# A change to a kernel

A Trainium2 kernel in raw Bass. Each change is traced through the code before it is run; then its result is given, and at the end why.

## The inputs

From the reference program:

~~~python
kernel_name = 'mk_adaln_d1_jaxref_r4_b2f533'
~~~

The reference program's inputs, by name, type and shape:

~~~text
L0_attn_x: float32 [8, 512, 256]
L0_attn_Wq: float32 [256, 256]
L0_attn_bq: float32 [256]
L0_attn_Wk: float32 [256, 256]
L0_attn_bk: float32 [256]
L0_attn_Wv: float32 [256, 256]
L0_attn_bv: float32 [256]
L0_attn_Wo: float32 [256, 256]
L0_attn_bo: float32 [256]
L0_attn_token_positions: int32 [512]
L0_ffn_switch_w: float32 [256, 8]
L0_ffn_switch_b: float32 [8]
L0_ffn_w1: float32 [8, 256, 1024]
L0_ffn_b1: float32 [8, 1024]
L0_ffn_w2: float32 [8, 1024, 256]
L0_ffn_b2: float32 [8, 256]
L0_c: float32 [8, 256]
L0_wmod: float32 [256, 1536]
~~~

## The kernel

This version passes the check below. Parts that the changes do not touch are left out, as marked.

~~~python
import concourse.bass as bass
from concourse import mybir
from contextlib import ExitStack, nullcontext
from math import prod
F32 = mybir.dt.float32
F16 = mybir.dt.float16
BF16 = mybir.dt.bfloat16
I32 = mybir.dt.int32
ALU = mybir.AluOpType
ACT = mybir.ActivationFunctionType
AX = mybir.AxisListType
B, S, D = 8, 512, 256
H = 16
DK = D // H
P = 128
QT = S // P
NT = B * QT
KC = D // P
E, F = 8, 1024
# ... lines 20 to 22 left out
G = H // HG
NU = B * G
# ... lines 25 to 27 left out
SCALE = 1.0 / DK ** 0.5
LN_EPS = 1e-5
ADA_MIN = 0.25
LEAD = 5
# ... lines 32 to 43 left out
EXP_UPTO = [1 + max(i for i, s in enumerate(EXP_SHOTS) if s[0] == kb) for kb in range(QT)]
P_AT = [HG * sum(S - P * k for k in range(kb)) for kb in range(QT + 1)]
# ... lines 46 to 49 left out
def build(nc, x, wq, bq, wk, bk, wv, bv, wo, bo, switch_w, switch_b, w1, b1, w2, b2, c, wmod,
          rope_cos, rope_sin, out):
    with ExitStack() as whole:
        sems = {}
        def sem(name):
            if name not in sems:
# ... lines 56 to 62 stand in the diff
        mod_t = sb("mod_t", [P, 6 * KC, B])
        ident = sb("ident", [P, P])
        ident16 = sb("ident16", [P, P], F16)
        attention_part(nc, sem, x, wq, bq, wk, bk, wv, bv, wo, bo, c, wmod, rope_cos, rope_sin,
                       row_dram, gates_dram, mod_t, ident, ident16)
# ... lines 68 to 83 left out
def attention_part(nc, sem, x, wq, bq, wk, bk, wv, bv, wo, bo, c, wmod, rope_cos, rope_sin,
                   row_dram, gates_dram, mod_t, ident, ident16):
    with ExitStack() as ctx:
        def sb(name, shape, dt=F32):
            return ctx.enter_context(nc.sbuf_tensor(name, shape, dt))
# ... lines 89 to 93 left out
        xr = sb("xr", [P, 2, QT, D])
# ... lines 95 to 100 left out
        h_t = sb("h_t", [P, KC, P])
        rot_a = sb("rot_a", [P, 2 * D])
        rot_b = sb("rot_b", [P, 2 * D])
        rot = sb("rot", [P, 2 * D])
        q_aug = sb("q_aug", [P, 2, QT, H * HW], F16)
        k_aug = sb("k_aug", [P, H * HW], F16)
        q_t = sb("q_t", [P, 2, H // 2, S], F16)
        k_t = sb("k_t", [P, 2, H // 2, S], F16)
        v_sb = sb("v_sb", [P, 2, QT, H, 32])
        prob = sb("prob", [P, 2, P_AT[QT]])
# ... lines 111 to 113 left out
        att = sb("att", [P, 2, QT, D])
        att_t = sb("att_t", [P, KC, P])
        gated = sb("gated", [P, D])
        w_qkv = sb("w_qkv", [P, KC, 3 * D])
        w_o = sb("w_o", [P, KC, D])
# ... lines 119 to 126 stand in the diff
        ps_max, ps_sc = bank_pair("ps_max"), bank_pair("ps_sc")
        ps_pv, ps_nd = bank("ps_pv"), bank("ps_nd")
        nat = prob[:, 0, 0:3 * KC * D].rearrange("p (w c i) -> p w c i", w=3, c=KC)
        nat_o = prob[:, 1, 0:KC * D].rearrange("p (c i) -> p c i", c=KC)
        wmod_sb = prob[:, 0, 1536:1536 + KC * 6 * D].rearrange("p (c n) -> p c n", c=KC)
        c_sb = prob[0:B, 1, 512:512 + D]
# ... lines 133 to 144 stand in the diff
        xr_loaded = [sem("xr_loaded0"), sem("xr_loaded1")]
# ... lines 146 to 163 stand in the diff
        max_ps, max_done, negmax_done = sem("max_ps"), sem("max_done"), sem("negmax_done")
        shift_ps, shift_kept = sem("shift_ps"), sem("shift_kept")
        sc_ps, exp_done, masked = sem("sc_ps"), sem("exp_done"), sem("masked")
        pv_ps, u_kept, den_ps = sem("pv_ps"), sem("u_kept"), sem("den_ps")
        recip_done, att_done = sem("recip_done"), sem("att_done")
        o_ps, gated_done, x1_done = sem("o_ps"), sem("gated_done"), sem("x1_done")
        block = ctx.enter_context(nc.Block())
        def place(n):
            return (n // QT) % 2, n % QT
        def lead_banks(T):
            return (ps_b[:, :], ps_a[:, :]) if T % 2 == (LEAD - 1) % 2 else (ps_sc[:, 1, :], ps_sc[:, 0, :])
        @block.sync
# ... lines 176 to 199 stand in the diff
            def store_x1(b):
                sp.wait_ge(x1_done, QT * (b + 1))
                sp.dma_start(x1_v[b], xr[:, b % 2, :, :]).then_inc(x1_stored[b % 2], 16)
            def load_xr(b):
                sp.wait_ge(x1_stored[b % 2], 16 * (b // 2))
                sp.dma_start(xr[:, b % 2, :, :], x_v[b]).then_inc(xr_loaded[b % 2], 16)
            sp.dma_start(row_dram[:, AT_GATE:AT_GATE + D].rearrange("(b s) d -> b s d", b=B),
                         gates_dram[1].rearrange("(b d) -> b d", b=B)[:, None, :].to_broadcast([B, S, D])).then_inc(gate_rows_saved, 16)
            load_xs(2)
            for b in range(2, B):
                if b + 1 < B:
# ... lines 211 to 213 left out
            for b in range(B - 2, B):
                store_x1(b)
            for half in range(2):
                sp.wait_ge(x1_stored[half], 16 * (B // 2))
            sp.wait_ge(gate_rows_saved, 16)
        @block.gpsimd
        def _(pool):
            nc.gpsimd.memset(ident[:, :], 0.0).then_inc(idents_done, 1)
            nc.gpsimd.memset(ident16[:, :], 0.0).then_inc(idents_done, 1)
            pool.wait_ge(idents_done, 2)
# ... lines 224 to 230 stand in the diff
            nc.gpsimd.memset(k_aug[:, :].rearrange("p (h w) -> p h w", w=HW)[:, :, 3 * DK:3 * DK + 1], 1.0).then_inc(consts_done, 1)
            nc.gpsimd.memset(k_aug[:, :].rearrange("p (h w) -> p h w", w=HW)[:, :, 3 * DK + 1:HW], 0.0).then_inc(consts_done, 1)
# ... lines 233 to 239 stand in the diff
            def rotate(T):
                par, t = place(T)
# ... lines 242 to 260 stand in the diff
                    nc.gpsimd.affine_select(out=tri_w[half, side, :], in_=tri_w[half, side, :], compare_op=ALU.not_equal, fill=1.0,
# ... lines 262 to 268 stand in the diff
                                        pattern=[[0, 2], [0, HW]], channel_multiplier=-1).then_inc(consts_done, 1)
                for side, cols, fill in ((0, slice(0, P), 0.0), (1, slice(0, HW), 1.0), (1, slice(HW, P), 0.0)):
# ... lines 271 to 277 stand in the diff
                    rstd_of(T + 2)
            for U in range(NU):
                T = U + LEAD
                clear_future(U, 0)
                if T < NT:
                    rotate(T)
# ... lines 284 to 291 stand in the diff
            pe.wait_ge(idents_done, 4)
            def weight_transposes(w, ps):
                for ic in range(KC):
                    for oc in range(KC):
                        last = nc.tensor.transpose(ps[:, (ic * KC + oc) * P:(ic * KC + oc + 1) * P],
                                                   w[:, oc, ic * P:(ic + 1) * P], ident[:, :])
                last.then_inc(wt_ps, 1)
            def modulation(first_part, ps):
                for n in range(2 * KC):
                    at = first_part * D + n * P
                    for k in range(KC):
                        last = mm(ps[:, n * B:(n + 1) * B], wmod_sb[:, k, at:at + P], c_t[:, k, :],
                                  start=(n == 0 and k == 0), stop=(k == KC - 1), skip_group_check=True)
                last.then_inc(mod_ps, 1)
            def raw_gates(ps):
                for n, part in enumerate((2, 5)):
                    for k in range(KC):
                        last = mm(ps[0:B, n * D:(n + 1) * D], c_t[:, k, :], wmod_sb[:, k, part * D:(part + 1) * D],
                                  start=(n == 0 and k == 0), stop=(k == KC - 1), skip_group_check=True)
                last.then_inc(gates_ps, 1)
            pe.wait_ge(silu_done, 1)
            for k in range(KC):
                last = nc.tensor.transpose(ps_b[:, k * B:(k + 1) * B], c_silu[:, k * P:(k + 1) * P], ident[0:B, 0:B])
            last.then_inc(ct_ps, 1)
            pe.wait_ge(w_loaded, 48)
            for n, ps in enumerate((ps_sc[:, 0, :], ps_sc[:, 1, :], ps_max[:, 0, :])):
                weight_transposes(nat[:, n, :, :], ps)
# ... lines 319 to 321 left out
            def x_transposes(T, ps, divided=0):
                pe.wait_ge(xhat_done, T + 1)
                ge(pe, att_done, divided)
                for k in range(KC):
                    last = nc.tensor.transpose(ps[:, k * P:(k + 1) * P], xhat[:, k * P:(k + 1) * P], ident[:, :])
                last.then_inc(xt_ps, 1)
            def project_qk(T, k, ps, kept_before):
# ... lines 329 to 343 stand in the diff
                pe.wait_ge(hi_done, 2 * T + 2)
                pe.wait_ge(lo_done, 2 * T + 2)
                pe.wait_ge(row_cleared, T + 1)
                for m in range(H // 2):
                    last = nc.tensor.transpose(ps.bitcast(F16)[:, m * P:(m + 1) * P],
                                               q_aug[:, par, t, m * P:(m + 1) * P], ident16[:, :])
                last.then_inc(aug_ps, 1)
            def k_transposes(T, ps):
                pe.wait_ge(v_kept, T + 1)
                for m in range(H // 2):
                    last = nc.tensor.transpose(ps.bitcast(F16)[:, m * P:(m + 1) * P],
                                               k_aug[:, m * P:(m + 1) * P], ident16[:, :])
                last.then_inc(aug_ps, 1)
            def max_scores(V, s):
                par, g = place(V)
# ... lines 359 to 364 left out
                for m in range(n):
                    pair = 2 * g + first + m
                    for j in range(2):
                        rows = slice(HW * j, HW * (j + 1))
                        mm(ps_max[:, j, m * L:(m + 1) * L], q_t[rows, par, pair, qt * P:(qt + 1) * P],
                           k_t[rows, par, pair, 0:L], start=(m == 0), stop=False, skip_group_check=True)
                for side in range(2):
                    for j in range(2):
                        rows = slice(HW * j, HW * (j + 1))
                        at = L - P + HW * side
                        o = ps_max[:, j, 0:n * L].rearrange("p (m l) -> p m l", m=n)[:, :, at:at + HW]
                        last = mm(o, tri_w[rows, side, :], tri[rows, 0:n, :], start=False, stop=(side == 1),
                                  skip_group_check=True)
                last.then_inc(max_ps, 1)
            def shift_rows(V):
                par, g = place(V)
# ... lines 381 to 388 left out
            def scores(U, s):
                par, g = place(U)
# ... lines 391 to 396 left out
                for m in range(n):
                    pair = 2 * g + first + m
                    for j in range(2):
                        rows = slice(HW * j, HW * (j + 1))
                        last = mm(ps_sc[:, j, m * L:(m + 1) * L], k_t[rows, par, pair, kb * P:(kb + 1) * P],
                                  q_t[rows, par, pair, kb * P:S], start=(m == 0), stop=(m == n - 1),
                                  skip_group_check=True)
                last.then_inc(sc_ps, 1)
            def weigh(U, kb):
                par, g = place(U)
                pe.wait_ge(masked, QT * U + kb + 1)
                L = S - P * kb
                p_kb = prob[:, U % 2, P_AT[kb]:P_AT[kb + 1]].rearrange("p (j m q) -> p j m q", j=2, m=2)
                for m in range(2):
                    for j in range(2):
                        col = 2 * m + j
                        last = mm(ps_pv[32 * col:32 * col + 32, kb * P:S], v_sb[:, par, kb, HG * g + col, :],
                                  p_kb[:, j, m, :], start=(kb == 0), stop=(kb == QT - 1), skip_group_check=True)
# ... lines 415 to 425 left out
            def att_transposes(X, units):
                par, t = place(X)
                pe.wait_ge(att_done, units)
                ge(pe, x1_done, X)
                for k in range(KC):
                    last = nc.tensor.transpose(ps_nd[:, k * P:(k + 1) * P], att[:, par, t, k * P:(k + 1) * P], ident[:, :])
                last.then_inc(att_tp, 1)
# ... lines 433 to 445 stand in the diff
                for k in range(KC):
                    project_qk(T, k, ps_q, T - 1)
                project_v(T, ps_v, T - 1)
                if T + 1 < LEAD:
                    x_transposes(T + 1, ps_pv)
                if T == 0:
                    pe.wait_ge(wo_loaded, 16)
                    weight_transposes(nat_o, ps_max[:, 1, :])
                if T == 1:
# ... lines 455 to 460 stand in the diff
                    k_transposes(T - 1, ps_v)
# ... lines 462 to 468 stand in the diff
            for U in range(NU):
                T, V, X = U + LEAD, U + 1, U - QT
                for s in range(NSHOT):
                    if V < NU:
# ... lines 473 to 485 left out
                    if s == 4:
                        if X >= 0:
                            att_transposes(X, U)
                        weigh(U, 1)
                    if s == 5:
                        if X >= 0:
                            project_out(X)
# ... lines 493 to 498 left out
                        if V < NU:
                            shift_rows(V)
            weigh(NU - 1, 3)
            tokens_first(NU - 1)
            for X in range(NT - QT, NT):
                att_transposes(X, NU)
                project_out(X)
        @block.scalar
        def _(act):
            act.wait_ge(c_loaded, 16)
            nc.scalar.activation(c_exp, c_sb, ACT.Exp, scale=-1.0).then_inc(c_exp_done, 1)
            for n, ps in enumerate((ps_sc[:, 0, :], ps_sc[:, 1, :], ps_max[:, 0, :])):
                act.wait_ge(wt_ps, n + 1)
                nc.scalar.activation(w_qkv[:, :, n * D:(n + 1) * D], ps.rearrange("p (i o) -> p i o", i=KC),
                                     ACT.Copy).then_inc(wt_kept, 1)
            def keep_v(T, ps, after_unit=None):
                par, t = place(T)
# ... lines 516 to 518 left out
                nc.scalar.activation(v_sb[:, par, t, :, 0:DK], ps[:, 0:D].rearrange("p (h d) -> p h d", h=H),
                                     ACT.Copy).then_inc(v_kept, 1)
            def hi_parts(T):
                par, t = place(T)
                act.wait_ge(rot_done, T + 1)
                r = rot[:, :].rearrange("p (w h d) -> p w h d", w=2, h=H)
                q_v = q_aug[:, par, t, :].rearrange("p (h w) -> p h w", w=HW)[:, :, 0:4 * DK]
                q_v = q_v.rearrange("p h (a d) -> p h a d", d=2 * DK)[:, :, :, 0:DK]
                k_v = k_aug[:, :].rearrange("p (h w) -> p h w", w=HW)[:, :, 0:2 * DK].rearrange("p h (a d) -> p h a d", a=2)
                for w, v in ((0, q_v), (1, k_v)):
                    nc.scalar.activation(v, r[:, w, :, None, :].to_broadcast([P, H, 2, DK]), ACT.Copy).then_inc(hi_done, 1)
            def keep_kt(T, ps):
                par, t = place(T)
                act.wait_ge(aug_ps, 2 * T + 2)
                nc.scalar.activation(k_t[:, par, :, t * P:(t + 1) * P],
                                     ps.bitcast(F16).rearrange("p (m q) -> p m q", q=P), ACT.Copy).then_inc(kt_kept, 1)
            def keep_att(X):
                act.wait_ge(att_tp, X + 1)
                nc.scalar.activation(att_t[:, :, :].rearrange("p k m -> p (k m)"), ps_nd[:, 0:KC * P], ACT.Copy).then_inc(att_kept, 1)
            def keep_shift(V):
                par, g = place(V)
# ... lines 540 to 542 left out
            def exps(U, s):
# ... lines 544 to 546 left out
                p_kb = prob[:, U % 2, P_AT[kb]:P_AT[kb + 1]].rearrange("p (j mq) -> p j mq", j=2)
# ... lines 548 to 552 left out
            for T in range(LEAD):
                keep_v(T, lead_banks(T)[1])
                if T == 0:
                    act.wait_ge(wt_ps, 4)
                    nc.scalar.activation(w_o[:, :, :], ps_max[:, 1, :].rearrange("p (i o) -> p i o", i=KC), ACT.Copy).then_inc(wt_kept, 1)
# ... lines 558 to 561 left out
            act.wait_ge(gates_saved, 16)
            keep_shift(0)
            for U in range(NU):
                T, V, X = U + LEAD, U + 1, U - QT
                for s in range(NSHOT):
# ... lines 567 to 572 left out
                    if s == 4 and X >= 0:
                        keep_att(X)
                if T < NT:
                    keep_kt(T, ps_a[:, :])
                if V < NU:
                    keep_shift(V)
            keep_u(NU - 1)
            for X in range(NT - QT, NT):
                keep_att(X)
        @block.vector
        def _(dve):
            done = [0]
            def link(ins):
                done[0] += 1
                ins.then_inc(setup_chain, 1)
                dve.wait_ge(setup_chain, done[0])
            one_plus = mod_s[:, 0, :]
            dve.wait_ge(c_exp_done, 1)
# ... lines 591 to 602 stand in the diff
                nc.vector.tensor_copy(mod_t[:, at:at + KC, :], ps[:, 0:KC * B].rearrange("p (n b) -> p n b", b=B)).then_inc(mod_kept, 1)
                nc.vector.tensor_scalar(mod_t[:, at + KC:at + 2 * KC, :], ps[:, KC * B:2 * KC * B].rearrange("p (n b) -> p n b", b=B),
                                        1.0, None, ALU.add).then_inc(mod_kept, 1)
            def keep_gates():
                dve.wait_ge(gates_ps, 1)
                link(nc.vector.tensor_copy(mod_r, ps_nd[0:B, :].rearrange("p (g d) -> p g d", g=2)))
                link(nc.vector.tensor_scalar(mod_s, mod_r, 0.0, 2.0, ALU.is_ge, ALU.mult))
# ... lines 610 to 617 stand in the diff
                    dve.wait_ge(xs_loaded[par], 16 * (T // (2 * QT) + 1))
                nc.vector.bn_stats(bn[:, :], xs[:, par, t, :]).then_inc(stats_done, 1)
                dve.wait_ge(stats_done, T + 1)
                nc.vector.bn_aggr(mean_var[:, :], bn[:, :]).then_inc(mv_done, 1)
                dve.wait_ge(mv_done, T + 1)
                nc.vector.tensor_scalar(var_eps[:, :], mean_var[:, 1:2], LN_EPS, None, ALU.add).then_inc(var_done, 1)
            def normalise(T):
                par, t = place(T)
                dve.wait_ge(rstd_done, T + 1)
                nc.vector.tensor_scalar(xhat[:, :], xs[:, par, t, :], mean_var[:, 0:1], rstd[:, :],
                                        ALU.subtract, ALU.mult).then_inc(xhat_done, 1)
            def modulate(T, ps):
                b = T // QT
                dve.wait_ge(xt_ps, T + 1)
                for k in range(KC):
                    nc.vector.tensor_scalar(h_t[:, k, :], ps[:, k * P:(k + 1) * P],
                                            mod_t[:, KC + k, b:b + 1], mod_t[:, k, b:b + 1],
                                            ALU.mult, ALU.add).then_inc(ht_done, 1)
            def rope(T, ps):
                t = T % QT
                dve.wait_ge(qk_ps, T + 1)
                qk = ps.rearrange("p (h d) -> p h d", d=DK)
                nc.vector.tensor_tensor(rot_a[:, :].rearrange("p (h d) -> p h d", d=DK), qk,
                                        cos_t[:, t, None, :].to_broadcast([P, 2 * H, DK]), ALU.mult).then_inc(rope_done, 1)
                qk2 = ps.rearrange("p (h d two) -> p h d two", two=2, d=DK // 2)
                b2 = rot_b[:, :].rearrange("p (h d two) -> p h d two", two=2, d=DK // 2)
                s2 = sin_t[:, t, :].rearrange("p (d two) -> p d two", two=2)
                for e in range(2):
                    nc.vector.tensor_tensor(b2[:, :, :, e], qk2[:, :, :, 1 - e],
                                            s2[:, None, :, e].to_broadcast([P, 2 * H, DK // 2]), ALU.mult).then_inc(rope_done, 1)
            def lo_parts(T):
                par, t = place(T)
                dve.wait_ge(hi_done, 2 * T + 2)
                r = rot[:, :].rearrange("p (w h d) -> p w h d", w=2, h=H)
                q_v = q_aug[:, par, t, :].rearrange("p (h w) -> p h w", w=HW)
                k_v = k_aug[:, :].rearrange("p (h w) -> p h w", w=HW)
                nc.vector.tensor_tensor(q_v[:, :, DK:2 * DK], r[:, 0], q_v[:, :, 0:DK], ALU.subtract).then_inc(lo_done, 1)
                nc.vector.tensor_tensor(k_v[:, :, 2 * DK:3 * DK], r[:, 1], k_v[:, :, 0:DK], ALU.subtract).then_inc(lo_done, 1)
            def keep_qt(T, ps):
                par, t = place(T)
                dve.wait_ge(aug_ps, 2 * T + 1)
                nc.vector.tensor_copy(q_t[:, par, :, t * P:(t + 1) * P],
                                      ps.bitcast(F16).rearrange("p (m q) -> p m q", q=P)).then_inc(qt_kept, 1)
            def maxima(V, s):
# ... lines 662 to 665 left out
                nc.vector.tensor_reduce(dst, ps_max[:, :, 0:n * L].rearrange("p j (m l) -> p j m l", m=n),
                                        AX.X, ALU.max).then_inc(max_done, 1)
            def negated(V):
                par, g = place(V)
                dve.wait_ge(max_done, NSHOT * V + NSHOT)
                q_v = q_aug[:, par, :, :].rearrange("p t (h w) -> p t h w", w=HW)
                nc.vector.tensor_scalar(q_v[:, :, HG * g:HG * (g + 1), 3 * DK], row_max[:, V % 2, :, :],
                                        -1.0, None, ALU.mult).then_inc(negmax_done, 1)
            def divide(W):
                par, g = place(W)
                dve.wait_ge(den_ps, W + 1)
                sums = ps_nd[:, :].rearrange("p (t c d) -> p t c d", t=QT, c=HG)
                nc.vector.reciprocal(recip[:, :, :], sums[:, :, :, DK]).then_inc(recip_done, 1)
                dve.wait_ge(recip_done, W + 1)
                nc.vector.tensor_tensor(att[:, par, :, HG * DK * g:HG * DK * (g + 1)].rearrange("p t (c d) -> p t c d", c=HG),
                                        sums[:, :, :, 0:DK], recip[:, :, :, None].to_broadcast([P, QT, HG, DK]),
                                        ALU.mult).then_inc(att_done, 1)
            def residual(X):
                par, t = place(X)
                if t == 0:
                    dve.wait_ge(xr_loaded[par], 16 * (X // (2 * QT) + 1))
# ... lines 687 to 692 stand in the diff
            nc.vector.tensor_copy(c_t, ps_b[:, 0:KC * B].rearrange("p (c b) -> p c b", c=KC)).then_inc(ct_kept, 1)
            normalise(0)
            keep_modulation(0, ps_nd, 1)
            dve.wait_ge(mod_kept, 2)
            dve.wait_ge(rope_loaded, 32)
            modulate(0, ps_pv)
            statistics(1)
            normalise(1)
            for T in range(LEAD):
# ... lines 702 to 704 left out
                if T + 2 <= LEAD:
                    statistics(T + 2)
                if T:
                    keep_qt(T - 1, lead_banks(T - 1)[0])
                if T + 2 <= LEAD:
# ... lines 710 to 715 stand in the diff
            keep_qt(LEAD - 1, ps_b[:, :])
            modulate(LEAD, ps_nd)
# ... lines 718 to 724 stand in the diff
                    if V < NU:
                        maxima(V, s)
                    if s == 0 and X > 0:
                        residual(X - 1)
                    if s == 1 and T < NT:
# ... lines 730 to 739 left out
                if V < NU:
# ... lines 741 to 745 left out
            residual(NU - 1 - QT)
            divide(NU - 1)
            for X in range(NT - QT, NT):
                residual(X)
def route_part(nc, sem, row_dram, w1, b1, w2, b2, switch_w, switch_b, logits, mod_t, ident,
               w1_hi, w1_lo, w2_hi, w2_lo, b1_t, b2_parts, token, tile_e, slots, fetch):
    with ExitStack() as ctx:
        def sb(name, shape, dt=F32):
            return ctx.enter_context(nc.sbuf_tensor(name, shape, dt))
# ... lines 755 to 765 left out
        h_t = sb("h_t2", [P, 2, KC, S])
# ... lines 767 to 790 left out
        in_row = h_t[:, :, :, :].rearrange("p a c s -> p (a c s)").bitcast(F16)[:, 0:NT * P].rearrange("p (t r) -> p t r", r=P)
        spare = x1[:, :, :, :].rearrange("p a t d -> p (a t d)").bitcast(F16)
        in_tile = spare[:, 0:NT * NSLOT_T].rearrange("p (t j) -> p t j", j=NSLOT_T)
        parts = spare[:, NT * NSLOT_T:3 * NT * NSLOT_T].rearrange("p (t a j) -> p t a j", a=2, j=NSLOT_T)
        BR = E * D // P
        b2_f, b2_rest, b2_s = sb("b2_f", [BR, P]), sb("b2_rest", [BR, P]), sb("b2_s", [BR, 3, P], BF16)
# ... lines 797 to 817 left out
        def batches(eng, step):
            for u in range(2):
                step(0, u)
            with eng.Fori(1, B // 2 - 1) as i:
                for u in range(2):
                    step(i, u)
            for u in range(2):
                step(B // 2 - 1, u)
        def last(i):
            return isinstance(i, int) and i == B // 2 - 1
# ... lines 828 to 844 left out
        def _(sp):
# ... lines 846 to 849 left out
            sp.dma_start(sw_b[:, :], switch_b.partition_broadcast(P)).then_inc(small_in, 16)
# ... lines 851 to 873 left out
            store_rows(B - 1, 1)
            for c in (2, 3):
                next_chunk(B // 2 - 1, c)
            sp.wait_ge(gate_done, 1)
            sp.dma_start(row_dram[:, AT_P:AT_P + 1].rearrange("(t p) o -> p (t o)", p=P), gate_p,
                         allow_slow_non_contiguous=True).then_inc(gate_saved, 16)
# ... lines 880 to 884 left out
            for u in range(2):
                sp.wait_ge(rows_stored[u], 16 * (B // 2))
        @block.gpsimd
        def _(pool):
# ... lines 889 to 894 left out
            def low_half(e, c, scaled_before):
                pool.wait_ge(raw_scaled[c], scaled_before + 1)
                nc.gpsimd.tensor_tensor(chunk(w1_lo, w2_lo, e, c), staged(c), chunk(w1_hi, w2_hi, e, c),
                                        ALU.subtract).then_inc(w_lo_done[c], 1)
# ... lines 899 to 919 left out
            for u in range(2):
                pool.wait_ge(rows_stored[u], 16 * (B // 2))
# ... lines 922 to 928 left out
        def _(pe):
            mm = nc.tensor.matmul
# ... lines 931 to 938 left out
            def step(i, u):
                b = 2 * i + u
                pe.wait_ge(ht_done, KC * b + KC)
                for t in range(QT):
                    for k in range(KC):
                        at = (t % 2) * D + k * P
                        done = nc.tensor.transpose(ps_row[t // 2][:, at:at + P], h_t[:, u, k, t * P:(t + 1) * P], ident[:, :])
# ... lines 946 to 950 left out
                for t in range(QT):
                    for k in range(KC):
                        done = mm(ps_logit[:, t * E:(t + 1) * E], h_t[:, u, k, t * P:(t + 1) * P], sw[:, k, :],
                                  start=(t == 0 and k == 0), stop=(k == KC - 1), skip_group_check=True)
# ... lines 955 to 961 left out
            mm(ps_rank[:, 0:NT * E], ahead[:, :], flat, start=True, stop=True)
            mm(ps_rank[:, NT * E:2 * NT * E], ones[:, :], flat, start=False, stop=True, skip_group_check=True).then_inc(rank_ps, 1)
            pe.wait_ge(tables_done, 3)
            for T in range(NT):
                done = mm(ps_token[:, 0:2 * NSLOT_T], in_row[:, T, :], parts[:, T, :, :].rearrange("p a j -> p (a j)"),
# ... lines 967 to 999 left out
        def _(dve):
            def statistics(b, par, load_count):
# ... lines 1002 to 1010 left out
                nc.vector.tensor_scalar(var_eps[:, :], mean_var[:, :, 1], LN_EPS, None, ALU.add).then_inc(var, 1)
            def low_rows(b, par):
                for q in range(2):
                    dve.wait_ge(hi_done, 2 * b + q + 1)
                    pair = rows[:, par, 2 * q:2 * q + 2, :]
                    nc.vector.tensor_tensor(pair[:, :, D:2 * D], ps_row[q][:, :].rearrange("p (t d) -> p t d", t=2),
                                            pair[:, :, 0:D], ALU.subtract).then_inc(lo_done, 1)
            def low_half(e, c):
                dve.wait_ge(w_hi_done[c], e + 1)
                nc.vector.scalar_tensor_tensor(out=chunk(w1_lo, w2_lo, e, c), in0=staged(c), scalar=W_SCALE,
                                               in1=chunk(w1_hi, w2_hi, e, c), op0=ALU.mult,
                                               op1=ALU.subtract).then_inc(w_lo_done[c], 1)
            def step(i, u):
                b = 2 * i + u
                dve.wait_ge(rs, b + 1)
                for t in range(QT):
                    nc.vector.tensor_scalar(xhat[:, t, :], x1[:, u, t, :], mean_var[:, t, 0:1], rstd[:, t:t + 1],
                                            ALU.subtract, ALU.mult).then_inc(xh, 1)
# ... lines 1029 to 1035 left out
                for k in range(KC):
                    nc.vector.tensor_scalar(h_t[:, u, k, :], ps_xt[k][:, :],
                                            mod_t[:, 4 * KC + k, bass.ds(b, 1)], mod_t[:, 3 * KC + k, bass.ds(b, 1)],
                                            ALU.mult, ALU.add).then_inc(ht_done, 1)
# ... lines 1040 to 1043 left out
            nc.vector.tensor_tensor(b2_rest[:, :], b2_f[:, :], b2_s[:, 0, :], ALU.subtract).then_inc(b2_mid, 1)
# ... lines 1045 to 1047 left out
            nc.vector.tensor_tensor(b2_f[:, :], b2_rest[:, :], b2_s[:, 1, :], ALU.subtract).then_inc(b2_mid, 1)
# ... lines 1049 to 1051 left out
            low_rows(B - 1, 1)
            low_half(B // 2 - 1, 2)
            done = [0]
            def link(ins):
                done[0] += 1
                ins.then_inc(chain, 1)
                dve.wait_ge(chain, done[0])
            tt, ts, red = nc.vector.tensor_tensor, nc.vector.tensor_scalar, nc.vector.tensor_reduce
            dve.wait_ge(logit_kept, B)
            dve.wait_ge(small_in, 48)
            dve.wait_ge(iotas, 10)
            link(tt(logits[:, :, :], logits[:, :, :], sw_b[:, None, :].to_broadcast([P, NT, E]), ALU.add))
            link(red(top, logits[:, :, :], AX.X, ALU.max))
            top_b = top[:, :, None].to_broadcast([P, NT, E])
            tt(shifted, logits[:, :, :], top_b, ALU.subtract).then_inc(shifted_done, 1)
            link(tt(onehot, logits[:, :, :], top_b, ALU.is_equal))
            link(tt(cum_a, onehot, iota_e, ALU.mult))
            link(red(first, cum_a, AX.X, ALU.min))
            ins = tt(onehot, iota_e, first[:, :, None].to_broadcast([P, NT, E]), ALU.is_equal)
            ins.then_inc(onehot_done, 1)
            dve.wait_ge(exp_done, 1)
            link(red(denom, tmp, AX.X, ALU.add))
            link(nc.vector.reciprocal(prob_max, denom))
            ts(gate_p, prob_max, 1.0 / W_SCALE, None, ALU.mult).then_inc(gate_done, 1)
# ... lines 1076 to 1078 left out
            link(tt(within, within, cum_a, ALU.subtract))
            a, b2_ = cum_a, cum_b
            step = 1
            while step < NT:
                nc.vector.tensor_copy(b2_[:, 0:step, :], a[:, 0:step, :]).then_inc(chain, 1)
                done[0] += 1
                link(tt(b2_[:, step:NT, :], a[:, step:NT, :], a[:, 0:NT - step, :], ALU.add))
                a, b2_ = b2_, a
                step *= 2
            link(tt(jcmp[:, :, :], iota_j[:, None, :].to_broadcast([P, E, NT]),
                    a[:, NT - 1, :, None].to_broadcast([P, E, NT]), ALU.is_lt))
            link(red(tiles_of, jcmp[:, :, :], AX.X, ALU.add))
            ta, tb = tiles_of, tiles_a
            step = 1
            while step < E:
                nc.vector.tensor_copy(tb[:, 0:step], ta[:, 0:step]).then_inc(chain, 1)
                done[0] += 1
                link(tt(tb[:, step:E], ta[:, step:E], ta[:, 0:E - step], ALU.add))
                ta, tb = tb, (tiles_b if ta is tiles_of else ta)
                step *= 2
            link(tt(start_of, ta, tiles_of, ALU.subtract))
            link(ts(start_of, start_of, float(P), None, ALU.mult))
            link(tt(ecmp[:, :, :], iota_i[:, :, None].to_broadcast([P, NSLOT_T, E]), ta[:, None, :].to_broadcast([P, NSLOT_T, E]), ALU.is_ge))
            link(red(expert_f, ecmp[:, :, :], AX.X, ALU.add))
# ... lines 1103 to 1116 left out
            tt(parts[:, :, 0, :], in_tile, tile_no[:, :, None].to_broadcast([P, NT, NSLOT_T]), ALU.mult).then_inc(tables_done, 1)
            ts(parts[:, :, 1, :], in_tile, iota_p[:, :], None, ALU.mult).then_inc(tables_done, 1)
# ... lines 1119 to 1123 left out
            ts(token[:, :], token_f, -float(P), None, ALU.add).then_inc(slots_found, 1)
            for c in (1, 3):
                low_half(E - 1, c)
def expert_part(nc, sem, ident16, w1_hi, w1_lo, w2_hi, w2_lo, b1_t, b2_parts, token, tile_e,
                slots, of_slots, fetch, out):
    with ExitStack() as ctx:
        def sb(name, shape, dt=F32):
            return ctx.enter_context(nc.sbuf_tensor(name, shape, dt))
# ... lines 1132 to 1168 left out
        def _(pe):
            mm = nc.tensor.matmul
# ... lines 1171 to 1247 left out
        def _(dve):
            def halves(j):
                for q in range(2):
# ... lines 1251 to 1255 left out
                    nc.vector.tensor_tensor(hid_lo[:, j % 2, sl, :], hid[:, j % 2, sl, :], hid_hi[:, j % 2, sl, :],
                                            ALU.subtract).then_inc(lo_done, 1)
            def keep_y(j):
                dve.wait_ge(y_ps, j + 1)
                ge(dve, y_stored[j % 2], 16 * (j // 2))
                nc.vector.scalar_tensor_tensor(out=y[:, j % 2, :], in0=ps_y[j % 2][:, 0:D], scalar=slots[:, j % NB, AT_P:AT_P + 1],
                                               in1=slots[:, j % NB, AT_GATE:AT_GATE + D], op0=ALU.mult, op1=ALU.mult).then_inc(gated, 1)
                dve.wait_ge(gated, j + 1)
                nc.vector.tensor_tensor(y[:, j % 2, :], y[:, j % 2, :], slots[:, j % NB, AT_X1:AT_X1 + D],
                                        ALU.add).then_inc(y_kept, 1)
# ... lines 1266 to 1294 left out
~~~

## The check

Each version is built for the chip and then run in the instruction-level simulator with its race detector on. The run must end, and the outputs must be finite and agree with the reference within bounds. A version can fail by a data race, a semaphore race, a deadlock, NaN or inf, wrong values, a read of memory that it has not written, or a refusal by the build. The simulator fills memory that was never written with NaN and refuses most reads of bytes that still belong to an earlier tile.

## Change 1, to the kernel above

~~~diff
--- before.py
+++ after.py
@@ -56,7 +56,7 @@
                 sems[name] = whole.enter_context(nc.semaphore(name))
             return sems[name]
         row_dram = nc.dram_tensor("row_dram", [B * S, ROW], F32, kind="Internal").ap()
-        gates_dram = nc.dram_tensor("gates_dram", [2, B * D], F32, kind="Internal").ap()
+        gates_dram = nc.dram_tensor("gates_dram", [3, B * D], F32, kind="Internal").ap()
         def sb(name, shape, dt=F32):
             return whole.enter_context(nc.sbuf_tensor(name, shape, dt))
         logits = sb("logits", [P, NT, E])
@@ -119,8 +119,11 @@
         gate_a = sb("gate_a", [P, B, D])
         cos_t = sb("cos_t", [P, QT, DK])
         sin_t = sb("sin_t", [P, QT, DK])
-        bias3 = sb("bias3", [3, 4 * D], BF16)
-        ones3 = sb("ones3", [3, P], BF16)
+        bias_qk = sb("bias_qk", [P, 2 * D])
+        rot_bias = sb("rot_bias", [P, QT, 2 * D])
+        bv_t = sb("bv_t", [P, KC])
+        bv_all = sb("bv_all", [P, KC, B])
+        gated_bias = sb("gated_bias", [P, B, D])
         tri_w = sb("tri_w", [P, 2, P], BF16)
         tri = sb("tri", [P, 2, HW], BF16)
         ps_a, ps_b = bank("ps_a"), bank("ps_b")
@@ -133,12 +136,11 @@
         c_exp = prob[0:B, 1, 768:768 + D]
         c_silu = prob[0:B, 1, 1024:1024 + D]
         c_t = prob[:, 1, 1280:1280 + KC * B].rearrange("p (c b) -> p c b", c=KC)
-        mod_r = prob[0:B, 1, 1536:1536 + 2 * D].rearrange("p (g d) -> p g d", g=2)
-        mod_s = prob[0:B, 1, 2048:2048 + 2 * D].rearrange("p (g d) -> p g d", g=2)
-        mod_m = prob[0:B, 1, 2560:2560 + 2 * D].rearrange("p (g d) -> p g d", g=2)
-        BR = 4 * D // 64
-        bias_f = sb("bias_f", [BR, 64])
-        bias_parts = sb("bias_parts", [BR, 3, 64], BF16)
+        mod_all = prob[0:B, 1, 1536:1536 + 3 * D].rearrange("p (g d) -> p g d", g=3)
+        mod_r, mod_c = mod_all[:, 0:2, :], mod_all[:, 2, :]
+        mod_s = prob[0:B, 1, 2304:2304 + 2 * D].rearrange("p (g d) -> p g d", g=2)
+        mod_m = prob[0:B, 1, 2816:2816 + 2 * D].rearrange("p (g d) -> p g d", g=2)
+        bo_rows = prob[0:B, 1, 3328:3328 + D]
         x_v = x.rearrange("b (t p) d -> b p t d", p=P)
         x1_v = row_dram[:, AT_X1:AT_X1 + D].rearrange("(b t p) d -> b p t d", t=QT, p=P)
         xs_loaded = [sem("xs_loaded0"), sem("xs_loaded1")]
@@ -146,18 +148,19 @@
         x1_stored = [sem("x1_stored0"), sem("x1_stored1")]
         w_loaded, wo_loaded, mod_loaded, c_loaded = sem("w_loaded"), sem("wo_loaded"), sem("mod_loaded"), sem("c_loaded")
         bias_loaded, rope_loaded = sem("bias_loaded"), sem("rope_loaded")
-        bias_spread = sem("bias_spread")
+        bias_turned, bv_spread, const_ps, const_added = sem("bias_turned"), sem("bv_spread"), sem("const_ps"), sem("const_added")
         idents_done, consts_done = sem("idents_done"), sem("consts_done")
         wt_ps, wt_kept, c_exp_done, silu_done = sem("wt_ps"), sem("wt_kept"), sem("c_exp_done"), sem("silu_done")
         ct_ps, ct_kept, mod_ps, mod_kept = sem("ct_ps"), sem("ct_kept"), sem("mod_ps"), sem("mod_kept")
         gates_ps, gates_done, gates_saved = sem("gates_ps"), sem("gates_done"), sem("gates_saved")
         gate_rows_saved = sem("gate_rows_saved")
-        gates_loaded, bias_split, setup_chain = sem("gates_loaded"), sem("bias_split"), sem("setup_chain")
+        gates_loaded, setup_chain = sem("gates_loaded"), sem("setup_chain")
         stats_done, rstd_done, xhat_done = sem("stats_done"), sem("rstd_done"), sem("xhat_done")
         mv_done, var_done = sem("mv_done"), sem("var_done")
         xt_ps, ht_done, qk_ps, v_ps = sem("xt_ps"), sem("ht_done"), sem("qk_ps"), sem("v_ps")
         rope_done, rot_done, hi_done, lo_done = (sem("rope_done"), sem("rot_done"), sem("hi_done"),
                                                  sem("lo_done"))
+        rot_summed = sem("rot_summed")
         row_cleared, pv0_ps = sem("row_cleared"), sem("pv0_ps")
         att_tp, att_kept = sem("att_tp"), sem("att_kept")
         v_kept, aug_ps, qt_kept, kt_kept = sem("v_kept"), sem("aug_ps"), sem("qt_kept"), sem("kt_kept")
@@ -176,24 +179,24 @@
         def _(sp):
             sp.dma_start(c_sb, c).then_inc(c_loaded, 16)
             sp.dma_start(xs[:, 0, :, :], x_v[0]).then_inc(xs_loaded[0], 16)
-            for n, b_ in enumerate((bq, bk, bv, bo)):
-                sp.dma_start(bias_f[n * BR // 4:(n + 1) * BR // 4, :], b_.rearrange("(a n) -> a n", n=64)).then_inc(bias_loaded, 16)
             for n, w in enumerate((wq, wk, wv)):
                 sp.dma_start(nat[:, n, :, :], w.rearrange("(c p) i -> p c i", p=P)).then_inc(w_loaded, 16)
             sp.dma_start(wmod_sb, wmod.rearrange("(c p) n -> p c n", p=P)).then_inc(mod_loaded, 16)
             sp.dma_start(cos_t[:, :, :], rope_cos.rearrange("(t p) d -> p t d", p=P)).then_inc(rope_loaded, 16)
             sp.dma_start(sin_t[:, :, :], rope_sin.rearrange("(t p) d -> p t d", p=P)).then_inc(rope_loaded, 16)
             sp.dma_start(nat_o, wo.rearrange("(c p) i -> p c i", p=P)).then_inc(wo_loaded, 16)
-            sp.wait_ge(bias_split, 3)
-            for n in range(3):
-                sp.dma_start(bias3[n:n + 1, :].rearrange("a (r e) -> a r e", e=64), bias_parts[:, n, :]).then_inc(bias_spread, 16)
+            for n, b_ in enumerate((bq, bk)):
+                sp.dma_start(bias_qk[:, n * D:(n + 1) * D], b_.partition_broadcast(P)).then_inc(bias_loaded, 16)
+            sp.dma_start(bv_t[:, :], bv.rearrange("(c p) -> p c", p=P), allow_slow_non_contiguous=True).then_inc(bias_loaded, 16)
+            sp.dma_start(bo_rows, bo.partition_broadcast(B)).then_inc(bias_loaded, 16)
             sp.dma_start(xs[:, 1, :, :], x_v[1]).then_inc(xs_loaded[1], 16)
             for b in range(2):
                 sp.dma_start(xr[:, b, :, :], x_v[b]).then_inc(xr_loaded[b], 16)
             sp.wait_ge(gates_done, 1)
-            sp.dma_start(gates_dram.rearrange("g (b d) -> b g d", b=B), mod_r).then_inc(gates_saved, 16)
+            sp.dma_start(gates_dram.rearrange("g (b d) -> b g d", b=B), mod_all).then_inc(gates_saved, 16)
             sp.wait_ge(gates_saved, 16)
             sp.dma_start(gate_a[:, :, :].rearrange("p b d -> p (b d)"), gates_dram[0].partition_broadcast(P)).then_inc(gates_loaded, 16)
+            sp.dma_start(gated_bias[:, :, :].rearrange("p b d -> p (b d)"), gates_dram[2].partition_broadcast(P)).then_inc(gates_loaded, 16)
             def load_xs(b):
                 sp.wait_ge(xhat_done, QT * (b - 1))
                 sp.dma_start(xs[:, b % 2, :, :], x_v[b]).then_inc(xs_loaded[b % 2], 16)
@@ -224,7 +227,6 @@
             for m in (ident, ident16):
                 nc.gpsimd.affine_select(out=m[:, :], in_=m[:, :], compare_op=ALU.not_equal, fill=1.0, base=0,
                                         pattern=[[-1, P]], channel_multiplier=1).then_inc(idents_done, 1)
-            nc.gpsimd.memset(ones3[:, :], 1.0).then_inc(consts_done, 1)
             nc.gpsimd.memset(neg_half[:, :], -0.5).then_inc(consts_done, 1)
             for half in range(2):
                 nc.gpsimd.memset(q_aug[:, half, :, :].rearrange("p t (h w) -> p (t h) w", w=HW)[:, :, 3 * DK:HW], 0.0).then_inc(consts_done, 1)
@@ -233,7 +235,7 @@
             v_rows = v_sb[:, :, :, :, :].rearrange("p a t h o -> p (a t h) o")
             nc.gpsimd.memset(v_rows[:, :, DK:DK + 1], 1.0).then_inc(consts_done, 1)
             nc.gpsimd.memset(v_rows[:, :, DK + 1:32], 0.0).then_inc(consts_done, 1)
-            pool.wait_ge(consts_done, 8)
+            pool.wait_ge(consts_done, 7)
             def rstd_of(T):
                 pool.wait_ge(var_done, T + 1)
                 nc.gpsimd.tensor_tensor(rstd[:, :], var_eps[:, :], neg_half[:, :], ALU.pow).then_inc(rstd_done, 1)
@@ -242,19 +244,47 @@
                 pool.wait_ge(rope_done, 3 * T + 3)
                 ge(pool, hi_done, 2 * T)
                 ge(pool, lo_done, 2 * T)
-                nc.gpsimd.tensor_tensor(rot[:, :], rot_a[:, :], rot_b[:, :], ALU.add).then_inc(rot_done, 1)
+                nc.gpsimd.tensor_tensor(rot[:, :], rot_a[:, :], rot_b[:, :], ALU.add).then_inc(rot_summed, 1)
+                pool.wait_ge(rot_summed, T + 1)
+                nc.gpsimd.tensor_tensor(rot[:, :], rot[:, :], rot_bias[:, t, :], ALU.add).then_inc(rot_done, 1)
                 q_v = q_aug[:, par, t, :].rearrange("p (h w) -> p h w", w=HW)
                 nc.gpsimd.memset(q_v[:, :, 3 * DK:3 * DK + 1], 0.0).then_inc(row_cleared, 1)
+            def turn_bias(t):
+                heads = bias_qk[:, :].rearrange("p (h d) -> p h d", d=DK)
+                spare = rot[:, :]
+                nc.gpsimd.tensor_tensor(spare.rearrange("p (h d) -> p h d", d=DK), heads,
+                                        cos_t[:, t, None, :].to_broadcast([P, 2 * H, DK]), ALU.mult).then_inc(bias_turned, 1)
+                turned = rot_bias[:, t, :].rearrange("p (h d two) -> p h d two", two=2, d=DK // 2)
+                pairs = bias_qk[:, :].rearrange("p (h d two) -> p h d two", two=2, d=DK // 2)
+                sines = sin_t[:, t, :].rearrange("p (d two) -> p d two", two=2)
+                for e in range(2):
+                    nc.gpsimd.tensor_tensor(turned[:, :, :, e], pairs[:, :, :, 1 - e],
+                                            sines[:, None, :, e].to_broadcast([P, 2 * H, DK // 2]), ALU.mult).then_inc(bias_turned, 1)
+                pool.wait_ge(bias_turned, 4 * t + 3)
+                nc.gpsimd.tensor_tensor(rot_bias[:, t, :], rot_bias[:, t, :], spare, ALU.add).then_inc(bias_turned, 1)
+                pool.wait_ge(bias_turned, 4 * t + 4)
+            def add_const(X):
+                par, t = place(X)
+                if t == 0:
+                    pool.wait_ge(xr_loaded[par], 16 * (X // (2 * QT) + 1))
+                if X == 0:
+                    pool.wait_ge(gates_loaded, 32)
+                nc.gpsimd.tensor_tensor(xr[:, par, t, :], xr[:, par, t, :], gated_bias[:, X // QT, :], ALU.add).then_inc(const_added, 1)
             def clear_future(U, kb):
                 pool.wait_ge(exp_done, NSHOT * U + EXP_UPTO[kb])
                 diag = prob[:, U % 2, P_AT[kb]:P_AT[kb + 1]].rearrange("p (h q) -> p h q", h=HG)[:, :, 0:P]
                 nc.gpsimd.affine_select(out=diag, in_=diag, compare_op=ALU.is_ge, fill=0.0, base=0,
                                         pattern=[[0, HG], [1, P]], channel_multiplier=-1).then_inc(masked, 1)
             rstd_of(0)
+            pool.wait_ge(bias_loaded, 64)
+            pool.wait_ge(rope_loaded, 32)
+            turn_bias(0)
             rstd_of(1)
+            for t in range(1, QT):
+                turn_bias(t)
             nc.gpsimd.memset(tri_w[:, :, :], 0.0).then_inc(consts_done, 1)
             nc.gpsimd.memset(tri[:, :, :], 0.0).then_inc(consts_done, 1)
-            pool.wait_ge(consts_done, 10)
+            pool.wait_ge(consts_done, 9)
             for j in range(2):
                 half = slice(HW * j, HW * (j + 1))
                 for side in range(2):
@@ -262,7 +292,7 @@
                                             base=HW * side, pattern=[[-1, P]], channel_multiplier=1).then_inc(consts_done, 1)
                 nc.gpsimd.affine_select(out=tri[half, :, :], in_=tri[half, :, :], compare_op=ALU.is_ge, fill=NEG, base=0,
                                         pattern=[[0, 2], [-1, HW]], channel_multiplier=1).then_inc(consts_done, 1)
-            pool.wait_ge(consts_done, 16)
+            pool.wait_ge(consts_done, 15)
             for j in range(2):
                 half = slice(HW * j, HW * (j + 1))
                 nc.gpsimd.affine_select(out=tri[half, :, :], in_=tri[half, :, :], compare_op=ALU.is_ge, fill=NEG, base=HW - 2,
@@ -271,7 +301,7 @@
                     n = cols.stop - cols.start
                     nc.gpsimd.affine_select(out=tri_w[half, side, cols], in_=tri_w[half, side, cols], compare_op=ALU.is_ge, fill=fill,
                                             base=HW - 2, pattern=[[0, n]], channel_multiplier=-1).then_inc(consts_done, 1)
-            pool.wait_ge(consts_done, 24)
+            pool.wait_ge(consts_done, 23)
             for T in range(LEAD):
                 rotate(T)
                 if T + 2 <= LEAD:
@@ -284,8 +314,12 @@
                 if T + 1 < NT:
                     rstd_of(T + 1)
                 clear_future(U, 1)
+                if U >= QT - 2 and U - QT + 2 < NT:
+                    add_const(U - QT + 2)
                 clear_future(U, 2)
                 clear_future(U, 3)
+            for X in range(NU - QT + 2, NT):
+                add_const(X)
         @block.tensor
         def _(pe):
             mm = nc.tensor.matmul
@@ -329,15 +363,13 @@
                 if k == 0:
                     pe.wait_ge(ht_done, KC * T + KC)
                     ge(pe, qt_kept, kept_before)
-                    mm(ps, ones3[:, :], bias3[:, 0:2 * D], start=True, stop=False)
-                last = mm(ps, h_t[:, k, :], w_qkv[:, k, 0:2 * D], start=False, stop=(k == KC - 1))
+                last = mm(ps, h_t[:, k, :], w_qkv[:, k, 0:2 * D], start=(k == 0), stop=(k == KC - 1))
                 if k == KC - 1:
                     last.then_inc(qk_ps, 1)
             def project_v(T, ps, kept_before):
                 ge(pe, kt_kept, kept_before)
-                mm(ps[:, 0:D], ones3[:, :], bias3[:, 2 * D:3 * D], start=True, stop=False)
                 for k in range(KC):
-                    last = mm(ps[:, 0:D], h_t[:, k, :], w_qkv[:, k, 2 * D:3 * D], start=False, stop=(k == KC - 1))
+                    last = mm(ps[:, 0:D], h_t[:, k, :], w_qkv[:, k, 2 * D:3 * D], start=(k == 0), stop=(k == KC - 1))
                 last.then_inc(v_ps, 1)
             def q_transposes(T, ps):
                 par, t = place(T)
@@ -433,13 +465,17 @@
             def project_out(X):
                 pe.wait_ge(att_kept, X + 1)
                 o = ps_nd[:, KC * P:KC * P + D]
-                mm(o, ones3[:, :], bias3[:, 3 * D:4 * D], start=True, stop=False, skip_group_check=True)
                 for k in range(KC):
-                    last = mm(o, att_t[:, k, :], w_o[:, k, :], start=False, stop=(k == KC - 1), skip_group_check=True)
+                    last = mm(o, att_t[:, k, :], w_o[:, k, :], start=(k == 0), stop=(k == KC - 1), skip_group_check=True)
                 last.then_inc(o_ps, 1)
+            def constant_row(ps):
+                pe.wait_ge(wt_kept, 4)
+                pe.wait_ge(bv_spread, 1)
+                for k in range(KC):
+                    last = mm(ps[0:B, 0:D], bv_all[:, k, :], w_o[:, k, :], start=(k == 0), stop=(k == KC - 1))
+                last.then_inc(const_ps, 1)
             x_transposes(0, ps_pv)
-            pe.wait_ge(consts_done, 8)
-            pe.wait_ge(bias_spread, 48)
+            pe.wait_ge(consts_done, 7)
             pe.wait_ge(wt_kept, 3)
             for T in range(LEAD):
                 ps_q, ps_v = lead_banks(T)
@@ -455,6 +491,7 @@
                     modulation(3, ps_max[:, 0, :])
                 if T == 2:
                     raw_gates(ps_nd)
+                    constant_row(ps_max[:, 1, :])
                 if T:
                     ps_q, ps_v = lead_banks(T - 1)
                     q_transposes(T - 1, ps_q)
@@ -462,7 +499,7 @@
             q_transposes(LEAD - 1, ps_b[:, :])
             k_transposes(LEAD - 1, ps_a[:, :])
             x_transposes(LEAD, ps_nd)
-            pe.wait_ge(consts_done, 24)
+            pe.wait_ge(consts_done, 23)
             for s in range(NSHOT):
                 max_scores(0, s)
             shift_rows(0)
@@ -591,12 +628,6 @@
             link(nc.vector.tensor_scalar(c_exp, c_exp, 1.0, None, ALU.add))
             link(nc.vector.reciprocal(one_plus, c_exp))
             nc.vector.tensor_tensor(c_silu, c_sb, one_plus, ALU.mult).then_inc(silu_done, 1)
-            dve.wait_ge(bias_loaded, 64)
-            for n in range(3):
-                nc.vector.tensor_copy(bias_parts[:, n, :], bias_f[:, :]).then_inc(bias_split, 1)
-                if n < 2:
-                    dve.wait_ge(bias_split, n + 1)
-                    link(nc.vector.tensor_tensor(bias_f[:, :], bias_f[:, :], bias_parts[:, n, :], ALU.subtract))
             def keep_modulation(first_part, ps, count):
                 dve.wait_ge(mod_ps, count)
                 at = first_part * KC
@@ -610,8 +641,10 @@
                 link(nc.vector.tensor_scalar(mod_m, mod_r, -1.0, None, ALU.mult))
                 link(nc.vector.tensor_tensor(mod_m, mod_m, mod_r, ALU.max))
                 link(nc.vector.tensor_scalar(mod_m, mod_m, ADA_MIN, None, ALU.max))
-                nc.vector.scalar_tensor_tensor(out=mod_r, in0=mod_s, scalar=-1.0, in1=mod_m, op0=ALU.add,
-                                               op1=ALU.mult).then_inc(gates_done, 1)
+                link(nc.vector.scalar_tensor_tensor(out=mod_r, in0=mod_s, scalar=-1.0, in1=mod_m, op0=ALU.add, op1=ALU.mult))
+                dve.wait_ge(const_ps, 1)
+                link(nc.vector.tensor_tensor(mod_c, ps_max[0:B, 1, 0:D], bo_rows, ALU.add))
+                nc.vector.tensor_tensor(mod_c, mod_c, mod_r[:, 0, :], ALU.mult).then_inc(gates_done, 1)
             def statistics(T):
                 par, t = place(T)
                 if t == 0:
@@ -687,6 +720,7 @@
                 dve.wait_ge(o_ps, X + 1)
                 nc.vector.tensor_tensor(gated[:, :], ps_nd[:, KC * P:KC * P + D], gate_a[:, X // QT, :], ALU.mult).then_inc(gated_done, 1)
                 dve.wait_ge(gated_done, X + 1)
+                dve.wait_ge(const_added, X + 1)
                 nc.vector.tensor_tensor(xr[:, par, t, :], xr[:, par, t, :], gated[:, :], ALU.add).then_inc(x1_done, 1)
             statistics(0)
             dve.wait_ge(ct_ps, 1)
@@ -710,6 +744,8 @@
                     normalise(T + 2)
                 if T == 1:
                     keep_modulation(3, ps_max[:, 0, :], 2)
+                    dve.wait_ge(bias_loaded, 64)
+                    nc.vector.tensor_copy(bv_all[:, :, :], bv_t[:, :, None].to_broadcast([P, KC, B])).then_inc(bv_spread, 1)
                 if T == 2:
                     keep_gates()
                 lo_parts(T)
@@ -718,7 +754,7 @@
             for s in range(NSHOT):
                 maxima(0, s)
             negated(0)
-            dve.wait_ge(gates_loaded, 16)
+            dve.wait_ge(gates_loaded, 32)
             for U in range(NU):
                 T, V, X = U + LEAD, U + 1, U - QT
                 for s in range(NSHOT):
~~~

### Trace

1. The diff, in order.
   - `gates_dram` grows to 3 rows.
   - `bias3`, `ones3`, `bias_f` and `bias_parts` go; `bias_qk`, `rot_bias`, `bv_t`, `bv_all` and `gated_bias` come.
   - The carve-up of `prob[0:B, 1]` changes: `mod_all`, `mod_s`, `mod_m`, `bo_rows`.
   - Semaphores: `bias_turned`, `bv_spread`, `const_ps`, `const_added` and `rot_summed` come; `bias_spread` and `bias_split` go.
   - SP: four bias DMAs, three gate rows saved, a second load on `gates_loaded`.
   - Pool: one memset fewer and lower `consts_done` counts, two-step `rotate`, `turn_bias`, `add_const`.
   - PE: bias matmuls dropped, `start=(k == 0)`, `constant_row` on `ps_max[:, 1]`.
   - DVE: bias split dropped, `keep_gates` extended, `bv_all` copy, residual waits on `const_added`, `gates_loaded` 32.

2. Overlaps in `prob` half 1: `nat_o` 0-512, `c_sb` to 768, `c_exp` to 1024, `c_silu` to 1280, `c_t` 1280-1296, `mod_all` 1536-2304, `mod_s` 2304-2816, `mod_m` 2816-3328, `bo_rows` 3328-3584. With heads in groups of 4, `P_AT[QT]` is 4*1280 = 5120, so all fit and are disjoint. Could exponentials overwrite them early? ACT has `act.wait_ge(gates_saved, 16)` before the unit loop. That save follows `gates_done`, the last instruction of `keep_gates`, and `bo_rows` and `mod_m` are read before it. The slots are free by then.

3. Space. Large visible attention buffers: `xs` (its shape is hidden, but its DMAs match `xr`) and `xr` 16 KiB, `q_aug` 16, `q_t` 16, `k_t` 16, `v_sb` 16, `prob` 40, `att` 8, `gate_a` 8, `w_qkv` 6, `w_o` 2, the rotation buffers 6, and roughly 9 of small ones. That is near 159 KiB; the new tensors add about 18. The sum is near 177, against about 208 usable by the Trainium skill's SBUF page, which leaves a wide margin for the hidden small tensors.

4. `consts_done`. Early memsets: `neg_half` 1, `q_aug` 2, `k_aug` 2, `v_rows` 2 = 7. The two tri memsets give 9. Per `j`, two `tri_w` selects and one `tri` give 3, so 15. Then per `j`, one `tri` and three `tri_w` give 4, so 23. Waits 7, 9, 15, 23 and PE's 7 and 23 all agree.

5. Bias loads. `bq`, `bk`, `bv`, `bo` give 4*16 = 64, and both Pool and DVE wait for the full 64. Pool reads `bias_qk`, `cos_t` and `sin_t` after 64 and `rope_loaded` 32. DVE reads `bv_t` after 64 at T=1, and `bo_rows` at T=2 on the same queue. No partial count is used.

6. `turn_bias`. t=0: the product into `rot` gives 1, two sine writes give 3, wait 3, sum gives 4, wait 4. t=1 waits 7 and 8; t=3 waits 15 and 16. The two `e` writes cover every even and odd column of `rot_bias[:, t]`, so nothing unwritten is read. Could the scratch use of `rot` meet `rotate(0)` or ACT? `rotate(0)` follows wait 16 on Pool, and `hi_parts(0)` waits `rot_done` 1, which only `rotate(0)` raises. `rstd_of(1)` sits between and waits `var_done` 2; DVE reaches `statistics(1)` without needing the turned bias. No cycle.

7. `rotate(T)`: first add, `rot_summed` T+1, wait T+1, in-place add, `rot_done`. The GPSIMD page warns that program order is no barrier between cores; the wait covers it. The first add still waits for `hi_done` 2T and `lo_done` 2T, so readers of the old `rot` are finished. RoPE is linear, and the bias uses the same `1 - e` pairing and cosines as `rope`, so the values match. `rot_a` is reusable no later than before, since both adds precede `rot_done`.

8. Accumulation flags. `project_qk` and `project_v` formerly opened with a bias matmul, start=True; now k=0 opens and k=1 adds. By the PSUM page the first matmul clears the bits and overwrites, so each group is still well formed. In `project_out` the k=0 opening clears bits in `ps_nd`; the transposed columns there keep their data, as only bits are cleared.

9. `constant_row`. Bank `ps_max[:, 1]` earlier held the transposed `wo`; `pe.wait_ge(wt_kept, 4)` means ACT has read it. `bv_spread` 1 covers `bv_all`. Operands are [128, 8] and [128, 256] in fp32, output partitions 0-7, 256 columns, one bank. `bv_t[p, c]` is bv[c*128+p], matching the input chunks of `w_o[:, k, :]`. DVE reads after `const_ps` 1, with one PSUM operand and one SBUF operand, both at partition 0. Does `max_scores(0)` overwrite the row early? The DVE read is linked before `lo_parts(2)`, and PE's `q_transposes(2)` waits `lo_done` 6 before max scores begin. Closed.

10. Deadlock around T=2: PE needs `bv_spread` from DVE T=1, which sits behind `keep_modulation(3, ..)`, needing PE's T=1 `modulation`. Then DVE T=2 waits `aug_ps` 3 and `const_ps` 1; PE issues `constant_row`, then `q_transposes(1)`, neither needing anything from DVE's `keep_gates`. ACT's `wt_kept` 4 is at T=0. The graph moves on.

11. Gates. `mod_c` is (bv·Wo + bo) times gate 0, linked through `setup_chain`. Softmax weights sum to one after `divide`, so adding bv afterwards is exact algebra. The save covers 3 rows; row 2 is loaded after `gates_saved` 16, and both readers wait `gates_loaded` 32, the sum of two DMAs. Row 1 remains the second gate.

12. `add_const`. NU=NT=32. U=2 gives X=0, U=15 gives X=13, U=31 gives X=29, and the tail `range(30, 32)` gives 30 and 31: 32 increments. DVE's residual at unit U is X=U-5, needing `const_added` U-4, raised at Pool unit U-3. Could Pool block on a load that needs itself? Batch 2, X=8, is at Pool unit 10. Its load needs `x1_stored[0]` 16, hence `x1_done` 4, residual(3), at DVE unit 8, needing `const_added` 4 from Pool unit 5. No cycle; batch 7, X=28 at unit 30, needs residual(23) at unit 28, which holds too.

13. Races on `xr`: Pool waits for `xr_loaded[par]` at t=0, later t follow on its queue, and DVE waits both `xr_loaded` and `const_added`. The store waits `x1_done`, and a reload waits for that store. Each `X` touches its own slice. Closed.

14. Hidden lines could carry another `consts_done` wait; nothing printed suggests it. The semaphore total rises by three and cannot be formed here. The riskiest new access is Pool's in-place update of `xr`, closed by `dve.wait_ge(const_added, X + 1)` and the `xr_loaded` wait. The forecast is a pass.

Verdict before the run: it passes the check (chance of passing: 87 in 100).

### Result

The version passed the check. It also gave the right result on a Trainium2 chip.

## Why change 1 passed

A near version failed with a semaphore race:

~~~text
SemaphoreRace: DVE (I-6452) waits for semaphore $130 gates_loaded >= 16, which can be met by SP (I-71) (incremented it to 16) and also by SP (I-72) (incremented it to 32): on hardware the wait may pass after either.
~~~

From that version to this one:

~~~diff
--- before.py
+++ after.py
@@ -724,6 +724,4 @@
                 nc.vector.tensor_tensor(xr[:, par, t, :], xr[:, par, t, :], gated[:, :], ALU.add).then_inc(x1_done, 1)
             statistics(0)
-            dve.wait_ge(bias_loaded, 64)
-            nc.vector.tensor_copy(bv_all[:, :, :], bv_t[:, :, None].to_broadcast([P, KC, B])).then_inc(bv_spread, 1)
             dve.wait_ge(ct_ps, 1)
             nc.vector.tensor_copy(c_t, ps_b[:, 0:KC * B].rearrange("p (c b) -> p c b", c=KC)).then_inc(ct_kept, 1)
@@ -747,4 +745,6 @@
                 if T == 1:
                     keep_modulation(3, ps_max[:, 0, :], 2)
+                    dve.wait_ge(bias_loaded, 64)
+                    nc.vector.tensor_copy(bv_all[:, :, :], bv_t[:, :, None].to_broadcast([P, KC, B])).then_inc(bv_spread, 1)
                 if T == 2:
                     keep_gates()
@@ -755,5 +755,5 @@
                 maxima(0, s)
             negated(0)
-            dve.wait_ge(gates_loaded, 16)
+            dve.wait_ge(gates_loaded, 32)
             for U in range(NU):
                 T, V, X = U + LEAD, U + 1, U - QT
~~~

The easiest place to break was `gates_loaded`. The change gives it a second DMA: SP loads `gate_a` and then `gated_bias`, each with `.then_inc(gates_loaded, 16)`. DVE's wait before the unit loop guards `gate_a`, which `residual` multiplies by before it reaches `dve.wait_ge(const_added, X + 1)`.

The near version kept `dve.wait_ge(gates_loaded, 16)`. The message names that wait and both SP increments, I-71 to 16 and I-72 to 32, and says the wait may pass after either. In this version the line reads `dve.wait_ge(gates_loaded, 32)`, the full sum of both loads, so only one state meets it. In the kernel before the change 16 was sound, because `gate_a` was the only load on that semaphore.

The rule is in the message and in the Trainium skill's DMA page: when two DMAs in flight share a semaphore, increments of the later can fill the count of the earlier. Only the full sum shows that `gate_a` landed. Whether a chip would have read a stale `gate_a` in the near version was not run.

The other new accesses hold: `rotate` waits `rot_summed` before its in-place add, `constant_row` waits `wt_kept` 4 and `bv_spread` 1, and `residual` waits `const_added` before it updates `xr`.

The trace in hindsight. The forecast was right. Step 11 decided it: row 2 is loaded after `gates_saved` 16 and "both readers wait `gates_loaded` 32, the sum of two DMAs", which is the line the near version lacked. Steps 6, 9, 10, 12 and 13 recount correctly, among them 16 for `bias_turned`, 32 increments of `const_added`, and `residual(23)` at unit 28.

Step 7 is false where it says "`rot_a` is reusable no later than before": `rot_done` now comes after a second add, so reuse comes later than before, and stays safe.

Steps 3 and 14 left the hidden small tensors, the semaphore total and possible hidden `consts_done` waits open; the build and run settle them.

To carry over. When a change adds a second DMA to a semaphore that already has a waiter, check that every wait on it, including old ones on other engines, asks for the full sum of both increments, unless the second DMA's increment is ordered after that wait or after the first DMA's increment.
